# A change to a kernel

A Trainium2 kernel in Tile for eight cores. Each change is traced through the code before it is run; then its result is given, and at the end why.

## The inputs

From the reference program:

~~~python
kernel_name = 'mk_vit_tower_cls_d1_tok_img768_r4_ffe6b0'
~~~

The reference program's inputs, by name, type and shape, before any split over the cores:

~~~text
x: bfloat16 [8, 3, 128, 128]
cls_tok: bfloat16 [1, 1, 192]
L0_tok_W: bfloat16 [768, 192]
L0_tok_b: bfloat16 [192]
L0_tok_positions: bfloat16 [1, 192, 14, 14]
L0_tok_cls_embedding: bfloat16 [1, 1, 192]
L0_attn_Wqr: bfloat16 [192, 192]
L0_attn_Wqi: bfloat16 [192, 192]
L0_attn_Wkr: bfloat16 [192, 192]
L0_attn_Wki: bfloat16 [192, 192]
L0_attn_Wv: bfloat16 [192, 192]
L0_ffn_attn_q: bfloat16 [4, 192, 768]
L0_ffn_attn_k: bfloat16 [4, 192, 768]
L0_ffn_attn_v: bfloat16 [4, 192, 768]
L0_ffn_attn_o: bfloat16 [4, 768, 192]
L0_ffn_ffn_wi: bfloat16 [4, 192, 768]
L0_ffn_ffn_wo: bfloat16 [4, 768, 192]
L0_ffn_ln1: bfloat16 [4, 192]
L0_ffn_ln2: bfloat16 [4, 192]
L0_ffn_ln_f: bfloat16 [192]
L0_ffn_rel_emb: bfloat16 [32, 12]
L0_ffn_gate_w: bfloat16 [2, 192, 8]
L0_ffn_moe_w1: bfloat16 [2, 8, 192, 768]
L0_ffn_moe_w2: bfloat16 [2, 8, 768, 192]
~~~

## The kernel

This version passes the check below.

~~~python
import ml_dtypes
import numpy as np
import concourse.bass as bass
from concourse import mybir
BF = mybir.dt.bfloat16
F32 = mybir.dt.float32
AF = mybir.ActivationFunctionType
OP = mybir.AluOpType
AX = mybir.AxisListType
ET = mybir.EngineType
N = 66
D = 192
H = 12
L = 4
E = 8
FF = 768
NEG_BUCKETS = [0, 1, 2, 3, 4, 5, 6, 7, 8, 8, 8, 8, 9, 9, 9, 9, 10, 10, 10, 10, 10, 10, 10] + [11] * 9 + [12] * 14 + [13] * 18 + [14] * 2
POS_BUCKETS = [0] + [b + 16 for b in NEG_BUCKETS[1:]]
def input_shard_spec():
    return {"x": (("core_a", "core_b", "hbm"), None, None, None)}
def _consts():
    oh = np.zeros((32, 262), np.float32)
    for i in range(131):
        d = i - 65
        b = POS_BUCKETS[d] if d >= 0 else NEG_BUCKETS[-d]
        oh[b, i] = 1.0
        oh[b, 131 + 130 - i] = 1.0
    c = np.zeros((128, 268), np.float32)
    c[:, 0:128] = np.eye(128)
    for j in range(N):
        c[j, 128 + N - 1 - j] = 1.0
    c[0, 194] = 1.0
    c[1, 195] = 1.0
    c[2, 196 : 194 + N] = 1.0
    c[0:N, 260:268] = np.arange(8)
    return c.astype(ml_dtypes.bfloat16), oh.astype(ml_dtypes.bfloat16)
def kernel(tc, ins, outs):
    nc = tc.nc
    out = outs[0]
    cst_np, oh_np = _consts()
    cst_d = nc.inline_tensor(cst_np, name="cst")
    oh_d = nc.inline_tensor(oh_np, name="oh")
    idf_d = nc.inline_tensor(np.eye(96, dtype=np.float32), name="idf")
    scr = nc.dram_tensor("bias_scr", [12, 262], BF)
    with (
        tc.tile_pool(name="w", bufs=1) as wp,
        tc.tile_pool(name="lw", bufs=3) as lwp,
        tc.tile_pool(name="mw", bufs=8) as mwp,
        tc.tile_pool(name="sb", bufs=2) as sp,
        tc.tile_pool(name="ph", bufs=1, space=bass.MemoryType.PSUM) as php,
        tc.tile_pool(name="pw", bufs=1, space=bass.MemoryType.PSUM) as pwp,
        tc.tile_pool(name="pa", bufs=6, space=bass.MemoryType.PSUM) as pap,
    ):
        with tc.manual_schedule(engines={ET.PE, ET.Activation, ET.DVE, ET.Pool, ET.SP}):
            mine = _body(tc, nc, ins, scr, cst_d, oh_d, idf_d, wp, lwp, mwp, sp, php, pwp, pap)
        every = mwp.tile([33, 8, 2 * D], BF, name="every", tag="w1")
        with tc.collective(replica_groups=[list(range(8))], shared_outs=[every[:]], sems=1) as cc:
            (recv,) = cc.sems
            inc = cc.remote_dma_broadcast_einops(every[:], mine[:], remote_sem=recv, repeat="R p f -> S p R f")
            cc.wait_inc(recv, inc, acquire=[every[:]])
        nc.sync.dma_start(out=out[:, :, :].rearrange("r (p s) f -> p r (s f)", s=2), in_=every[:])
def _body(tc, nc, ins, scr, cst_d, oh_d, idf_d, wp, lwp, mwp, sp, php, pwp, pap):
    V, S, G, T = nc.vector, nc.scalar, nc.gpsimd, nc.tensor
    def ps(shape, dt=F32):
        return pap.tile(shape, dt, name="pa", tag="pa")
    def wt(shape, name, dt=BF):
        return wp.tile(shape, dt, name=name)
    def st(shape, name, dt=F32):
        return sp.tile(shape, dt, name=name, tag=name)
    def mm(o, lhsT, rhs, start=False, stop=True):
        T.matmul(o, lhsT, rhs, start=start, stop=stop, skip_group_check=True)
    x2 = wt([96, 1032], "x2")
    xin = ins["x"]
    def load_x(r, c, eng):
        eng.dma_start(
            out=x2[r * 48 + c * 16 : r * 48 + (c + 1) * 16, 8 - 8 * r : 1032 - 8 * r].rearrange("p (a w) -> p a w", a=8),
            in_=xin[0, c, :, :].rearrange("(a i) w -> i a w", i=16),
        )
    wtok = wt([96, 8, D], "wtok")
    wtv = ins["L0_tok_W"][:, :].rearrange("(p r j) d -> r p j d", j=8, r=2)
    cst = wt([128, 268], "cst_sb")
    posf = wt([96, 2, 14, 14], "posf")
    rows = wt([3, D], "rows")
    relb = wt([32, H], "relb")
    oh = wt([32, 262], "oh_sb")
    lnr = wt([9, D], "lnr")
    idf = wt([96, 96], "idf_sb", F32)
    for c in range(3):
        load_x(0, c, nc.sync)
    for c in range(3):
        load_x(1, c, nc.scalar)
    nc.sync.dma_start(out=wtok[0:48], in_=wtv[0])
    nc.scalar.dma_start(out=wtok[48:96], in_=wtv[1])
    nc.sync.dma_start(out=cst[:], in_=cst_d[:])
    nc.scalar.dma_start(out=posf[:], in_=ins["L0_tok_positions"][0].rearrange("(c p) a b -> p c a b", p=96))
    aw = {}
    for i, nm in enumerate(("Wqr", "Wqi", "Wkr", "Wki", "Wv")):
        aw[nm] = wt([96, 2, D], "aw" + nm)
        (nc.sync, nc.scalar)[i == 1].dma_start(out=aw[nm][:], in_=ins["L0_attn_" + nm][:, :].rearrange("(c p) d -> p c d", p=96))
    S.preload_act_table_set("natural_log_exp_and_others")
    G.dma_start(out=rows[0:1, :], in_=ins["cls_tok"][0, :, :])
    G.dma_start(out=rows[1:2, :], in_=ins["L0_tok_cls_embedding"][0, :, :])
    G.dma_start(out=rows[2:3, :], in_=ins["L0_tok_b"][:].unsqueeze(0))
    G.dma_start(out=relb[:], in_=ins["L0_ffn_rel_emb"][:, :])
    G.dma_start(out=oh[:], in_=oh_d[:])
    G.dma_start(out=lnr[0:4, :], in_=ins["L0_ffn_ln1"][:, :])
    G.dma_start(out=lnr[4:8, :], in_=ins["L0_ffn_ln2"][:, :])
    G.dma_start(out=lnr[8:9, :], in_=ins["L0_ffn_ln_f"][:].unsqueeze(0))
    G.dma_start(out=idf[:], in_=idf_d[:])
    gw = {}
    for m in range(2):
        gw[2 * m + 1] = wt([96, 2, E], f"gw{m}")
        G.dma_start(out=gw[2 * m + 1][:], in_=ins["L0_ffn_gate_w"][m].rearrange("(c p) e -> p c e", p=96))
    wq, wk, wv, wo, wi, wf = [], [], [], [], [], []
    w1, w2 = {}, {}
    for l in range(L):
        for lst, nm, key in ((wq, "wq", "attn_q"), (wk, "wk", "attn_k"), (wv, "wv", "attn_v")):
            t = lwp.tile([96, 2, FF], BF, name=f"{nm}{l}", tag=nm)
            nc.sync.dma_start(out=t[:], in_=ins["L0_ffn_" + key][l].rearrange("(c p) f -> p c f", p=96))
            lst.append(t)
        t = lwp.tile([128, 6, D], BF, name=f"wo{l}", tag="wo")
        nc.sync.dma_start(out=t[:], in_=ins["L0_ffn_attn_o"][l].rearrange("(t p) d -> p t d", p=128))
        wo.append(t)
        t = lwp.tile([96, 2, FF], BF, name=f"wi{l}", tag="wi")
        nc.sync.dma_start(out=t[:], in_=ins["L0_ffn_ffn_wi"][l].rearrange("(c p) f -> p c f", p=96))
        wi.append(t)
        t = lwp.tile([128, 3, 2 * D], BF, name=f"wf{l}", tag="wf")
        nc.sync.dma_start(out=t[:], in_=ins["L0_ffn_ffn_wo"][l].rearrange("(t p s) d -> p t (s d)", p=128, s=2))
        wf.append(t)
        if l in (1, 3):
            m = l // 2
            w1[l], w2[l] = [], []
            for e in range(0, E, 2):
                a = mwp.tile([96, 2, 2, FF], BF, name=f"w1_{m}_{e}", tag="w1")
                b = mwp.tile([128, 2, 3, 2 * D], BF, name=f"w2_{m}_{e}", tag="w2")
                nc.sync.dma_start(out=a[:], in_=ins["L0_ffn_moe_w1"][m, e : e + 2].rearrange("e (c p) f -> p e c f", p=96))
                nc.sync.dma_start(out=b[:], in_=ins["L0_ffn_moe_w2"][m, e : e + 2].rearrange("e (t p s) d -> p e t (s d)", p=128, s=2))
                w1[l] += [a[:, 0], a[:, 1]]
                w2[l] += [b[:, 0], b[:, 1]]
    ident = cst[:, 0:128]
    i66 = cst[0:N, 0:N]
    i96 = cst[0:96, 0:96]
    anti = cst[0:N, 128 : 128 + N]
    sel = cst[0:3, 194 : 194 + N]
    ones = wt([96, 128], "ones")
    V.memset(ones[:], 1.0)
    epst = {}
    for e_ in (1e-5, 1e-6, 1e-11):
        t = wt([128, 1], f"eps{len(epst)}", F32)
        V.memset(t[:], e_)
        epst[e_] = t
    kbd4 = wt([128, 3, 4, N], "kbd4")
    V.memset(kbd4[:], 0.0)
    vm = wt([N, 2, 672], "vm")
    V.memset(vm[:], 0.0)
    ob = wt([N, 672], "ob")
    G.memset(ob[:], 0.0)
    G.memset(ob[:].rearrange("p (i w) -> p i w", w=112)[:, :, 0:16], 1.0)
    kbd, vbd = [], []
    for i in range(2):
        kbd.append(wt([128, 6, 2, N], f"kbd{i}"))
        vbd.append(wt([N, 6, 2, 128], f"vbd{i}"))
    G.memset(kbd[0][:], 0.0)
    G.memset(vbd[0][:], 0.0)
    e01 = wt([N, 2, 128], "e01")
    G.memset(e01[:], 0.0)
    G.memset(e01[:, 0, 0:64], 1.0)
    G.memset(e01[:, 1, 64:128], 1.0)
    posc = wt([96, 2, 14, 8], "posc")
    posr = wt([96, 2, 8, 8], "posr")
    pcv = posc[:].rearrange("p c a (b g) -> p (c a) b g", g=4)
    pfv = posf[:].rearrange("p c a (b g) -> p (c a) b g", g=7)
    V.tensor_copy(out=pcv[:, :, :, 0:1], in_=pfv[:, :, :, 0:1])
    V.tensor_copy(out=pcv[:, :, :, 1:4], in_=pfv[:, :, :, 1:6:2])
    psrc = posc[:].rearrange("p c (b a) g -> p (c b) a g", a=7)
    pdst = posr[:].rearrange("p c (b a) g -> p (c b) a g", a=4)
    V.tensor_copy(out=pdst[:, :, 0:1, :], in_=psrc[:, :, 0:1, :])
    V.tensor_copy(out=pdst[:, :, 1:4, :], in_=psrc[:, :, 1:6:2, :])
    hT0 = php.tile([96, 2, N], F32, name="hT", tag="hT")
    for j in range(8):
        for c in range(2):
            mm(hT0[:, c, 2:N], wtok[:, j, c * 96 : (c + 1) * 96], x2[:, 8 + j : 8 + j + 1009 : 16], start=(j == 0 and c == 0))
    for c in range(2):
        mm(hT0[:, c, 2:N], i96, posr[:, c].rearrange("p a b -> p (a b)"))
    for c in range(2):
        mm(hT0[:, c, :], rows[:, c * 96 : (c + 1) * 96], sel)
    wQ1 = wt([96, 2, H, 32], "wQ1")
    wQ2 = wt([96, 2, H, 32], "wQ2")
    wK1 = wt([96, 2, H, 32], "wK1")
    wVT = wt([96, 2, D], "wVT")
    def transp(nm):
        tp = ps([96, 2, D], BF)
        for c in range(2):
            for o in range(2):
                T.transpose(tp[:, c, o * 96 : (o + 1) * 96], aw[nm][:, o, c * 96 : (c + 1) * 96], i96)
        return tp, tp[:].rearrange("p c (h d) -> p c h d", d=16)
    def chain(ssum, parts, eps, scale, nm, cols=N):
        lg = st([parts, cols], "lg" + nm)
        S.activation(lg[:], ssum, AF.Ln, bias=epst[eps][0:parts, :], scale=scale)
        rs = st([parts, cols], "rs" + nm)
        S.activation(rs[:], lg[:], AF.Exp, scale=-0.5)
        return rs
    def mean_sub(hb, raw, dt, nm):
        ms = ps([96, N])
        for c in range(2):
            mm(ms[:], ones[:, 0:96], hb[:, c, :], start=(c == 0))
        hc = st([96, 2, N], "hc" + nm, dt)
        V.scalar_tensor_tensor(hc[:], ms[:].unsqueeze(1).to_broadcast([96, 2, N]), -1.0 / D, raw[:], op0=OP.mult, op1=OP.add)
        return hc
    def sumsq(sq):
        ss = ps([128, N])
        for c in range(2):
            mm(ss[:], ones[:], sq[:, c, :], start=(c == 0))
        return ss
    raw0 = sp.tile([96, 2, N], F32, name="raw0", tag="raw0", bufs=1)
    S.copy(raw0[:], hT0[:])
    hb = st([96, 2, N], "hb", BF)
    V.tensor_copy(out=hb[:], in_=hT0[:])
    tp, tpv = transp("Wqr")
    V.tensor_copy(out=wQ1[:, :, :, 0:16], in_=tpv)
    S.mul(wQ2[:, :, :, 16:32], tpv, -1.0)
    hcb = mean_sub(hb, raw0, BF, "a")
    sq = st([96, 2, N], "sq", BF)
    S.activation(sq[:], hcb[:], AF.Square)
    tp, tpv = transp("Wqi")
    V.tensor_copy(out=wQ1[:, :, :, 16:32], in_=tpv)
    S.copy(wQ2[:, :, :, 0:16], tpv)
    ss = ps([128, N])
    for c in range(2):
        mm(ss[:], ones[:], sq[:, c, :], start=(c == 0))
    ssc = ps([N, 1])
    for c in range(2):
        mm(ssc[:], sq[:, c, :], ones[:, 0:1], start=(c == 0))
    tpk, tpkv = transp("Wkr")
    V.tensor_copy(out=wK1[:, :, :, 0:16], in_=tpkv)
    rs = chain(ss[:], 128, 1e-5, 1.0 / D, "")
    rsc = chain(ssc[:], N, 1e-5, 1.0 / D, "c", 1)
    tpk, tpkv = transp("Wki")
    V.tensor_copy(out=wK1[:, :, :, 16:32], in_=tpkv)
    def proj(w, t, c):
        return w[:, c].rearrange("p h d -> p (h d)")[:, t * 128 : (t + 1) * 128]
    k1p = ps([128, 3, N])
    for t in range(3):
        for c in range(2):
            mm(k1p[:, t, :], proj(wK1, t, c), hcb[:, c, :], start=(t == 0 and c == 0))
    for i in range(4):
        sl = slice(i * 32, (i + 1) * 32)
        V.tensor_tensor(kbd4[sl, :, i, :], k1p[sl, :, :], rs[sl, :].unsqueeze(1).to_broadcast([32, 3, N]), op=OP.mult)
    q12p = ps([128, 6, N])
    for i, w in enumerate((wQ1, wQ2)):
        for t in range(3):
            for c in range(2):
                mm(q12p[:, i * 3 + t, :], proj(w, t, c), hcb[:, c, :], start=(i == 0 and t == 0 and c == 0))
    q12 = wt([128, 6, N], "q12")
    S.copy(q12[:], q12p[:])
    tp, _ = transp("Wv")
    S.copy(wVT[:], tp[:])
    lnw_f = wt([96, 2, 9], "lnw_f", F32)
    biasR = wt([N, H, N], "biasR")
    biasT = wt([N, H, N], "biasT")
    srp, sip, zt, szt = [], [], [], []
    parts = (((0, 0, 4), (1, 0, 2)), ((1, 2, 4), (2, 0, 4)))
    for g in range(2):
        pr = []
        for o in (0, 3):
            p_ = ps([N, 6, N])
            col = 0
            for t, a, b in parts[g]:
                mm(p_[:, col : col + b - a, :], q12[:, o + t, :], kbd4[:, t, a:b, :], start=(col == 0))
                col += b - a
            pr.append(p_)
        s1 = st([N, 6, N], "s1")
        S.activation(s1[:], pr[0][:], AF.Square, scale=rsc[:])
        s2 = st([N, 6, N], "s2")
        S.activation(s2[:], pr[1][:], AF.Square, scale=rsc[:])
        z = s1
        V.scalar_tensor_tensor(z[:].rearrange("p a b -> p (a b)"), s1[:].rearrange("p a b -> p (a b)"), 1.6e-17, s2[:].rearrange("p a b -> p (a b)"), op0=OP.max, op1=OP.add)
        zt.append((s1, s2))
        if g == 0:
            v0p = ps([N, D])
            for c in range(2):
                mm(v0p[:], hcb[:, c, :], wVT[:, c, :], start=(c == 0))
            for c in range(2):
                V.tensor_scalar_mul(
                    vm[:, c, :].rearrange("p (i w) -> p i w", w=112)[:, :, 0:16],
                    v0p[:, c * 96 : (c + 1) * 96].rearrange("p (i d) -> p i d", d=16),
                    rsc[:],
                )
    sds = []
    for g in range(2):
        sc, lz = zt[g]
        S.activation(lz[:], sc[:], AF.Ln, scale=0.0625)
        S.activation(sc[:], lz[:], AF.Exp, scale=0.5)
        mx = st([N, 6], "mx")
        V.tensor_reduce(mx[:], sc[:], axis=AX.X, op=OP.max)
        sd = st([N, 6, N], "sd", BF)
        V.tensor_tensor(sd[:], sc[:], mx[:].unsqueeze(2).to_broadcast([N, 6, N]), op=OP.subtract)
        sds.append(sd)
    tb_ps = ps([12, 262])
    T.matmul(tb_ps[:], relb[:], oh[:], start=True, stop=True)
    tb = wt([12, 262], "tb")
    V.tensor_copy(out=tb[:], in_=tb_ps[:])
    G.dma_start(out=scr[:, :], in_=tb[:])
    scr_t = scr[:, :].tensor
    G.dma_start(out=biasR[:], in_=bass.AP(scr_t, 0, [[1, N], [262, H], [1, N]]))
    G.dma_start(out=biasT[:], in_=bass.AP(scr_t, 131, [[1, N], [262, H], [1, N]]))
    G.memset(kbd[1][:], 0.0)
    G.memset(vbd[1][:], 0.0)
    lnp = ps([96, 2, 10], BF)
    for c in range(2):
        T.transpose(lnp[:, c, 0:9], lnr[:, c * 96 : (c + 1) * 96], ident[0:9, 0:9])
    V.tensor_copy(out=lnw_f[:], in_=lnp[:, :, 0:9])
    iota8 = wt([N, 8], "iota8", F32)
    V.tensor_copy(out=iota8[:], in_=cst[0:N, 260:268])
    h1 = wt([96, 2, N], "h1", F32)
    hb = st([96, 2, N], "hb", BF)
    for g in range(2):
        tq = ps([N, 6, N], BF)
        for j in range(6):
            T.transpose(tq[:, j, :], sds[g][:, j, :], i66)
        pt = st([N, 6, N], "pt", BF)
        S.activation(pt[:], tq[:], AF.Exp)
        sm = ps([96, N])
        for j in range(6):
            mm(sm[:], ob[:, j * 96 : (j + 1) * 96], pt[:, j, :], start=(j == 0))
        cx = ps([96, N])
        for j in range(6):
            mm(cx[:], vm[:, g, j * 96 : (j + 1) * 96], pt[:, j, :], start=(j == 0))
        lg = st([96, N], "lg0")
        S.activation(lg[:], sm[:], AF.Ln)
        rc = st([96, N], "rc0")
        S.activation(rc[:], lg[:], AF.Exp, scale=-1.0)
        cn = st([96, N], "cn0")
        V.tensor_tensor(cn[:], cx[:], rc[:], op=OP.mult)
        V.tensor_tensor(h1[:, g, :], cn[:], raw0[:, g, :], op=OP.add)
        V.tensor_copy(out=hb[:, g, :], in_=h1[:, g, :])
    hc = mean_sub(hb, h1, F32, "b")
    hT = php.tile([96, 2, N], F32, name="hT", tag="hT")
    hres = wt([96, 2, N], "hres", F32)
    def lnb(col):
        return lnw_f[:, :, col : col + 1].to_broadcast([96, 2, N])
    def bc(rs, n, parts=128):
        return rs[0:parts, :].unsqueeze(1).to_broadcast([parts, n, N])
    def up(w, nx, t, pst, n_, start):
        for c in range(2):
            mm(pst[:, n_, :], w[:, c, t * 128 : (t + 1) * 128], nx[:, c, :], start=(start and c == 0))
    def upf(w, nx, t, pst, n_, start):
        o = (t // 2) * 256 + t % 2
        for c in range(2):
            mm(pst[:, n_, :], w[:, c, o : o + 255 : 2], nx[:, c, :], start=(start and c == 0))
    def down(w, act, t, n_):
        for c in range(2):
            mm(hT[:, c, :], w[:, t, c * 96 : (c + 1) * 96], act[:, n_, :])
    def downf(w, act, t, n_):
        for c in range(2):
            o = (t % 2) * D + c * 96
            mm(hT[:, c, :], w[:, t // 2, o : o + 96], act[:, n_, :])
    for l in range(L):
        src = hc if l == 0 else hT
        kb, vb = kbd[l % 2], vbd[l % 2]
        hw = st([96, 2, N], "hw", BF)
        V.tensor_tensor(hw[:], src[:], lnb(l), op=OP.mult)
        sq = st([96, 2, N], "sq", BF)
        S.activation(sq[:], src[:], AF.Square)
        ss = ps([128, N])
        qp = ps([128, 6, N])
        kp = ps([128, 6, N])
        for t in range(3):
            up(wq[l], hw, t, qp, t, t == 0)
        for c in range(2):
            mm(ss[:], ones[:], sq[:, c, :], start=(c == 0))
        if l == 0:
            rs = chain(ss[:], 128, 1e-11, (1.0 + 1e-6) / D, "")
            rln = chain(ss[0:96, :], 96, 1e-5, 1.0 / D, "n")
        else:
            rs = chain(ss[:], 128, 1e-6, 1.0 / D, "")
        nx = st([96, 2, N], "nx", BF)
        G.tensor_tensor(nx[:], hw[:], bc(rs, 2, 96), op=OP.mult)
        if l == 0:
            G.tensor_tensor(hres[:], hc[:], bc(rln, 2, 96), op=OP.mult)
        for t in range(3):
            up(wk[l], hw, t, kp, t, t == 0)
        for t in range(3, 6):
            up(wq[l], hw, t, qp, t, False)
        for t in range(3, 6):
            up(wk[l], hw, t, kp, t, False)
        q = st([128, 6, N], "q", BF)
        for g in range(2):
            gs = slice(3 * g, 3 * g + 3)
            V.tensor_tensor(q[:, gs, :], qp[:, gs, :], bc(rs, 3), op=OP.mult)
            for hh in range(2):
                hs = slice(hh * 64, (hh + 1) * 64)
                V.tensor_tensor(kb[hs, gs, hh, :], kp[hs, gs, :], rs[hs, :].unsqueeze(1).to_broadcast([64, 3, N]), op=OP.mult)
        vps = [ps([N, 3, 2, 64]) for _ in range(2)]
        sps = [ps([N, 6, N])]
        mm(sps[0][:], anti, biasR[:, 0:6, :], start=True)
        def vproj(f):
            for c in range(2):
                mm(vps[f][:], nx[:, c, :], wv[l][:, c, f * 384 : (f + 1) * 384], start=(c == 0))
            S.copy(vb[:, f * 3 : (f + 1) * 3, 0, 0:64], vps[f][:, :, 0, :])
            S.copy(vb[:, f * 3 : (f + 1) * 3, 1, 64:128], vps[f][:, :, 1, :])
        vproj(0)
        for j in range(3):
            mm(sps[0][:, 2 * j : 2 * j + 2, :], q[:, j, :], kb[:, j])
        sps.append(ps([N, 6, N]))
        mm(sps[1][:], anti, biasR[:, 6:12, :], start=True)
        for j in range(3):
            mm(sps[1][:, 2 * j : 2 * j + 2, :], q[:, 3 + j, :], kb[:, 3 + j])
        ngs = []
        for g in range(2):
            ng = st([N, 6], "ng", BF)
            V.tensor_reduce(ng[:], sps[g][:], axis=AX.X, op=OP.max, negate=True)
            ngs.append(ng)
        stp = []
        for g in range(2):
            s_ = ps([N, 6, N])
            mm(s_[:], anti, biasT[:, g * 6 : (g + 1) * 6, :], start=True)
            for j in range(6):
                h = g * 6 + j
                mm(s_[:, j, :], kb[:, h // 2, h % 2, :], q[:, h // 2, :])
            stp.append(s_)
            if g == 0:
                vproj(1)
                for j in range(6):
                    mm(s_[:, j, :], ngs[0][:, j : j + 1].to_broadcast([N, N]), i66)
        for j in range(6):
            mm(stp[1][:, j, :], ngs[1][:, j : j + 1].to_broadcast([N, N]), i66)
        if l == 0:
            T.matmul(hT[:], idf[:], hres[:], start=True, stop=True, skip_group_check=True)
        pts = []
        for g in range(2):
            pt = st([N, 6, N], "pt", BF)
            S.activation(pt[:], stp[g][:], AF.Exp)
            pts.append(pt)
        cxs, css = [], []
        for g in range(2):
            pt = pts[g]
            sm = ps([128, 3, N])
            ptv = pt[:].rearrange("p (t a) q -> p t a q", a=2)
            for a in range(2):
                mm(sm[:], e01[:, a, :], ptv[:, :, a, :], start=(a == 0))
            cx = ps([128, 3, N])
            for j in range(6):
                h = g * 6 + j
                mm(cx[:, j // 2, :], vb[:, h // 2, h % 2, :], pt[:, j, :], start=(j == 0))
            lg = st([128, 3, N], "lg2")
            S.activation(lg[:], sm[:], AF.Ln)
            rc = st([128, 3, N], "rc2")
            S.activation(rc[:], lg[:], AF.Exp, scale=-1.0)
            cs = st([128, 3, N], "cs", BF)
            V.tensor_tensor(cs[:], cx[:], rc[:], op=OP.mult)
            css.append(cs)
        for g in range(2):
            for j in range(3):
                down(wo[l], css[g], g * 3 + j, j)
        moe = l in (1, 3)
        sq = st([96, 2, N], "sq", BF)
        S.activation(sq[:], hT[:], AF.Square)
        ha = st([128, 6, N], "ha", BF)
        if not moe:
            hw = st([96, 2, N], "hw", BF)
            V.tensor_tensor(hw[:], hT[:], lnb(4 + l), op=OP.mult)
            ss = ps([128, N])
            hps = [ps([128, 3, N]) for _ in range(2)]
            for t in range(3):
                upf(wi[l], hw, t, hps[0], t, t == 0)
            for c in range(2):
                mm(ss[:], ones[:], sq[:, c, :], start=(c == 0))
            rs = chain(ss[:], 128, 1e-6, 1.0 / D, "")
            for t in range(3):
                upf(wi[l], hw, 3 + t, hps[1], t, t == 0)
            for g in range(2):
                V.scalar_tensor_tensor(ha[:, 3 * g : 3 * g + 3, :], hps[g][:], 0.0, bc(rs, 3), op0=OP.max, op1=OP.mult)
            for t in range(6):
                downf(wf[l], ha, t, t)
            continue
        ss = ps([128, N])
        for c in range(2):
            mm(ss[:], ones[:], sq[:, c, :], start=(c == 0))
        rs = chain(ss[:], 128, 1e-6, 1.0 / D, "")
        S.preload_act_table_set("gelu_and_others")
        nx = st([96, 2, N], "nx", BF)
        for c in range(2):
            V.scalar_tensor_tensor(nx[:, c, :], hT[:, c, :], lnw_f[:, c, 4 + l : 5 + l], rs[0:96, :], op0=OP.mult, op1=OP.mult)
        gp = ps([N, E])
        for c in range(2):
            mm(gp[:], nx[:, c, :], gw[l][:, c, :], start=(c == 0))
        t8 = st([N, 8], "t8")
        V.max(t8[:], gp[:])
        ix = st([N, 8], "ix", mybir.dt.uint32)
        V.max_index(ix[:], t8[:], gp[:])
        hps = [ps([128, 3, N]) for _ in range(2)]
        for g in range(2):
            for t in range(3):
                upf(wi[l], nx, 3 * g + t, hps[g], t, t == 0)
        dl = st([N, 1], "dl")
        V.tensor_tensor(dl[:], t8[:, 0:1], t8[:, 1:2], op=OP.subtract)
        ixf = st([N, 2], "ixf")
        G.tensor_copy(out=ixf[:], in_=ix[:, 0:2])
        th = st([N, 1], "th")
        S.activation(th[:], dl[:], AF.Tanh, scale=0.5)
        V.tensor_scalar_max(ha[:, 0:3, :], hps[0][:], 0.0)
        g2 = st([N, 2], "g2")
        V.tensor_scalar(g2[:, 0:1], th[:], 0.5, 0.5, op0=OP.mult, op1=OP.add)
        V.tensor_scalar(g2[:, 1:2], th[:], -0.5, 0.5, op0=OP.mult, op1=OP.add)
        ca = st([N, E], "ca")
        V.tensor_scalar(ca[:], iota8[:], ixf[:, 0:1], g2[:, 0:1], op0=OP.is_equal, op1=OP.mult)
        cb = st([N, E], "cb")
        V.tensor_scalar(cb[:], iota8[:], ixf[:, 1:2], g2[:, 1:2], op0=OP.is_equal, op1=OP.mult)
        cw = st([N, E], "cw", BF)
        V.tensor_tensor(cw[:], ca[:], cb[:], op=OP.add)
        V.tensor_scalar_max(ha[:, 3:6, :], hps[1][:], 0.0)
        cwb = sp.tile([128, E, N], BF, name="cwb", tag="cwb", bufs=1)
        hes, ges = {}, {}
        def w1e(e):
            hp = ps([128, 6, N])
            for t in range(6):
                upf(w1[l][e], nx, t, hp, t, t == 0)
            ge = sp.tile([128, 6, N], BF, name="ge", tag="ge", bufs=4)
            S.activation(ge[:], hp[:], AF.Gelu)
            ges[e] = ge
        def w2e(e):
            gg = sp.tile([128, 6, N], BF, name="gg", tag="gg", bufs=3)
            V.tensor_tensor(gg[:], ges[e][:], cwb[:, e, :].unsqueeze(1).to_broadcast([128, 6, N]), op=OP.mult)
            for t in range(6):
                downf(w2[l][e], gg, t, t)
        w1e(0)
        w1e(1)
        for t in range(6):
            downf(wf[l], ha, t, t)
        for f in range(2):
            cp = ps([128, 4, N])
            for e in range(4):
                mm(cp[:, e, :], cw[:, f * 4 + e : f * 4 + e + 1].to_broadcast([N, 128]), i66, start=(e == 0))
            V.tensor_copy(out=cwb[:, f * 4 : f * 4 + 4, :], in_=cp[:])
        w1e(2)
        for e in range(E):
            w2e(e)
            if e + 3 < E:
                w1e(e + 3)
            if e + 3 == E - 1:
                S.preload_act_table_set("natural_log_exp_and_others")
    sq = st([96, 2, N], "sq", BF)
    S.activation(sq[:], hT[:], AF.Square)
    ss = sumsq(sq)
    fo = sp.tile([96, 2, N], F32, name="fo", tag="fo", bufs=1)
    V.tensor_tensor(fo[:], hT[:], lnb(8), op=OP.mult)
    rs = chain(ss[:], 128, 1e-6, 1.0 / D, "")
    f2 = sp.tile([96, 2, N], F32, name="f2", tag="f2", bufs=1)
    V.tensor_tensor(f2[:], fo[:], bc(rs, 2, 96), op=OP.mult)
    fb = st([96, 2, N], "fb", BF)
    V.tensor_tensor(fb[:], f2[:], h1[:], op=OP.add)
    ot = ps([33, 2, D], BF)
    for s_ in range(2):
        for c in range(2):
            T.transpose(ot[:, s_, c * 96 : (c + 1) * 96], fb[:, c, s_ : N : 2], i96)
    mine = wt([33, 2 * D], "mine")
    V.tensor_copy(out=mine[:], in_=ot[:].rearrange("p a d -> p (a d)"))
    return mine
~~~

## The check

Each version is built for the chip and then run in the instruction-level simulator with its race detector on. The run must end, and the outputs must be finite and agree with the reference within bounds. A version can fail by a data race, a semaphore race, a deadlock, NaN or inf, wrong values, a read of memory that it has not written, or a refusal by the build. The simulator fills memory that was never written with NaN and refuses most reads of bytes that still belong to an earlier tile. Tile gives a tile its slot at its first write; tiles of one tag take their slots in the order in which the code first writes them, while other ready work may be reordered; a deadlock over slots is found when the kernel is built.

## Change 1, to the kernel above

~~~diff
--- before.py
+++ after.py
@@ -76,7 +76,8 @@
             out=x2[r * 48 + c * 16 : r * 48 + (c + 1) * 16, 8 - 8 * r : 1032 - 8 * r].rearrange("p (a w) -> p a w", a=8),
             in_=xin[0, c, :, :].rearrange("(a i) w -> i a w", i=16),
         )
-    wtok = wt([96, 8, D], "wtok")
+    wtok_t = wt([96, 8 * D + 32], "wtok")
+    wtok = wtok_t[:, 0 : 8 * D].rearrange("p (j d) -> p j d", d=D)
     wtv = ins["L0_tok_W"][:, :].rearrange("(p r j) d -> r p j d", j=8, r=2)
     cst = wt([128, 268], "cst_sb")
     posf = wt([96, 2, 14, 14], "posf")
@@ -85,24 +86,30 @@
     oh = wt([32, 262], "oh_sb")
     lnr = wt([9, D], "lnr")
     idf = wt([96, 96], "idf_sb", F32)
-    for c in range(3):
-        load_x(0, c, nc.sync)
-    for c in range(3):
-        load_x(1, c, nc.scalar)
+    aw = {nm: wt([96, 2, D], "aw" + nm) for nm in ("Wqr", "Wqi", "Wkr", "Wki", "Wv")}
+    def load_aw(nm, eng):
+        eng.dma_start(out=aw[nm][:], in_=ins["L0_attn_" + nm][:, :].rearrange("(c p) d -> p c d", p=96))
+    load_x(0, 0, nc.sync)
+    load_x(1, 0, nc.scalar)
+    load_x(0, 2, G)
+    load_x(0, 1, nc.sync)
+    load_x(1, 1, nc.scalar)
+    load_x(1, 2, G)
     nc.sync.dma_start(out=wtok[0:48], in_=wtv[0])
     nc.scalar.dma_start(out=wtok[48:96], in_=wtv[1])
     nc.sync.dma_start(out=cst[:], in_=cst_d[:])
     nc.scalar.dma_start(out=posf[:], in_=ins["L0_tok_positions"][0].rearrange("(c p) a b -> p c a b", p=96))
-    aw = {}
-    for i, nm in enumerate(("Wqr", "Wqi", "Wkr", "Wki", "Wv")):
-        aw[nm] = wt([96, 2, D], "aw" + nm)
-        (nc.sync, nc.scalar)[i == 1].dma_start(out=aw[nm][:], in_=ins["L0_attn_" + nm][:, :].rearrange("(c p) d -> p c d", p=96))
+    load_aw("Wkr", nc.sync)
+    load_aw("Wqr", nc.scalar)
+    load_aw("Wki", nc.sync)
+    load_aw("Wqi", nc.sync)
+    load_aw("Wv", nc.sync)
     S.preload_act_table_set("natural_log_exp_and_others")
+    G.dma_start(out=relb[:], in_=ins["L0_ffn_rel_emb"][:, :])
+    G.dma_start(out=oh[:], in_=oh_d[:])
     G.dma_start(out=rows[0:1, :], in_=ins["cls_tok"][0, :, :])
     G.dma_start(out=rows[1:2, :], in_=ins["L0_tok_cls_embedding"][0, :, :])
     G.dma_start(out=rows[2:3, :], in_=ins["L0_tok_b"][:].unsqueeze(0))
-    G.dma_start(out=relb[:], in_=ins["L0_ffn_rel_emb"][:, :])
-    G.dma_start(out=oh[:], in_=oh_d[:])
     G.dma_start(out=lnr[0:4, :], in_=ins["L0_ffn_ln1"][:, :])
     G.dma_start(out=lnr[4:8, :], in_=ins["L0_ffn_ln2"][:, :])
     G.dma_start(out=lnr[8:9, :], in_=ins["L0_ffn_ln_f"][:].unsqueeze(0))
@@ -113,37 +120,53 @@
         G.dma_start(out=gw[2 * m + 1][:], in_=ins["L0_ffn_gate_w"][m].rearrange("(c p) e -> p c e", p=96))
     wq, wk, wv, wo, wi, wf = [], [], [], [], [], []
     w1, w2 = {}, {}
-    for l in range(L):
+    biasR = wt([N, H, N], "biasR")
+    biasT = wt([N, H, N], "biasT")
+    tb = wt([12, 262], "tb")
+    def padded(pool, name, tag, n):
+        t = pool.tile([128, n + 32], BF, name=name, tag=tag)
+        G.memset(t[:, n : n + 32], 0.0)
+        return t
+    def load_layer(l):
         for lst, nm, key in ((wq, "wq", "attn_q"), (wk, "wk", "attn_k"), (wv, "wv", "attn_v")):
             t = lwp.tile([96, 2, FF], BF, name=f"{nm}{l}", tag=nm)
             nc.sync.dma_start(out=t[:], in_=ins["L0_ffn_" + key][l].rearrange("(c p) f -> p c f", p=96))
             lst.append(t)
-        t = lwp.tile([128, 6, D], BF, name=f"wo{l}", tag="wo")
-        nc.sync.dma_start(out=t[:], in_=ins["L0_ffn_attn_o"][l].rearrange("(t p) d -> p t d", p=128))
+        t = padded(lwp, f"wo{l}", "wo", 6 * D)
+        nc.sync.dma_start(out=t[:, 0 : 6 * D].rearrange("p (t d) -> p t d", d=D), in_=ins["L0_ffn_attn_o"][l].rearrange("(t p) d -> p t d", p=128))
         wo.append(t)
+        if l == 0:
+            scr_t = scr[:, :].tensor
+            nc.sync.dma_start(out=biasR[:], in_=bass.AP(scr_t, 0, [[1, N], [262, H], [1, N]]))
+            nc.sync.dma_start(out=biasT[:], in_=bass.AP(scr_t, 131, [[1, N], [262, H], [1, N]]))
         t = lwp.tile([96, 2, FF], BF, name=f"wi{l}", tag="wi")
         nc.sync.dma_start(out=t[:], in_=ins["L0_ffn_ffn_wi"][l].rearrange("(c p) f -> p c f", p=96))
         wi.append(t)
-        t = lwp.tile([128, 3, 2 * D], BF, name=f"wf{l}", tag="wf")
-        nc.sync.dma_start(out=t[:], in_=ins["L0_ffn_ffn_wo"][l].rearrange("(t p s) d -> p t (s d)", p=128, s=2))
+        t = padded(lwp, f"wf{l}", "wf", 6 * D)
+        nc.sync.dma_start(out=t[:, 0 : 6 * D].rearrange("p (t x) -> p t x", t=3), in_=ins["L0_ffn_ffn_wo"][l].rearrange("(t p s) d -> p t (s d)", p=128, s=2))
         wf.append(t)
-        if l in (1, 3):
-            m = l // 2
-            w1[l], w2[l] = [], []
-            for e in range(0, E, 2):
-                a = mwp.tile([96, 2, 2, FF], BF, name=f"w1_{m}_{e}", tag="w1")
-                b = mwp.tile([128, 2, 3, 2 * D], BF, name=f"w2_{m}_{e}", tag="w2")
-                nc.sync.dma_start(out=a[:], in_=ins["L0_ffn_moe_w1"][m, e : e + 2].rearrange("e (c p) f -> p e c f", p=96))
-                nc.sync.dma_start(out=b[:], in_=ins["L0_ffn_moe_w2"][m, e : e + 2].rearrange("e (t p s) d -> p e t (s d)", p=128, s=2))
-                w1[l] += [a[:, 0], a[:, 1]]
-                w2[l] += [b[:, 0], b[:, 1]]
+    def load_moe(l):
+        m = l // 2
+        w1[l], w2[l] = [], []
+        for e in range(0, E, 2):
+            a = mwp.tile([96, 2, 2, FF], BF, name=f"w1_{m}_{e}", tag="w1")
+            b = padded(mwp, f"w2_{m}_{e}", "w2", 12 * D)
+            nc.sync.dma_start(out=a[:], in_=ins["L0_ffn_moe_w1"][m, e : e + 2].rearrange("e (c p) f -> p e c f", p=96))
+            nc.sync.dma_start(out=b[:, 0 : 12 * D].rearrange("p (e t x) -> p e t x", e=2, t=3), in_=ins["L0_ffn_moe_w2"][m, e : e + 2].rearrange("e (t p s) d -> p e t (s d)", p=128, s=2))
+            w1[l] += [a[:, 0], a[:, 1]]
+            w2[l] += [b[:, 0 : 6 * D + 32], b[:, 6 * D : 12 * D + 32]]
     ident = cst[:, 0:128]
     i66 = cst[0:N, 0:N]
     i96 = cst[0:96, 0:96]
     anti = cst[0:N, 128 : 128 + N]
     sel = cst[0:3, 194 : 194 + N]
-    ones = wt([96, 128], "ones")
-    V.memset(ones[:], 1.0)
+    ones_t = wt([128, 512], "ones")
+    V.memset(ones_t[:], 1.0)
+    ones = ones_t[0:96, 0:128]
+    wrm = pwp.tile([128, 512], F32, name="wrm")
+    def warm(n):
+        for _ in range(n):
+            T.matmul(wrm[:], ones_t[:, 0:128], ones_t[:], start=True, stop=True)
     epst = {}
     for e_ in (1e-5, 1e-6, 1e-11):
         t = wt([128, 1], f"eps{len(epst)}", F32)
@@ -153,6 +176,7 @@
     V.memset(kbd4[:], 0.0)
     vm = wt([N, 2, 672], "vm")
     V.memset(vm[:], 0.0)
+    V.memset(wtok_t[:, 8 * D :], 0.0)
     ob = wt([N, 672], "ob")
     G.memset(ob[:], 0.0)
     G.memset(ob[:].rearrange("p (i w) -> p i w", w=112)[:, :, 0:16], 1.0)
@@ -160,8 +184,8 @@
     for i in range(2):
         kbd.append(wt([128, 6, 2, N], f"kbd{i}"))
         vbd.append(wt([N, 6, 2, 128], f"vbd{i}"))
-    G.memset(kbd[0][:], 0.0)
-    G.memset(vbd[0][:], 0.0)
+        G.memset(kbd[i][:], 0.0)
+        G.memset(vbd[i][:], 0.0)
     e01 = wt([N, 2, 128], "e01")
     G.memset(e01[:], 0.0)
     G.memset(e01[:, 0, 0:64], 1.0)
@@ -176,10 +200,12 @@
     pdst = posr[:].rearrange("p c (b a) g -> p (c b) a g", a=4)
     V.tensor_copy(out=pdst[:, :, 0:1, :], in_=psrc[:, :, 0:1, :])
     V.tensor_copy(out=pdst[:, :, 1:4, :], in_=psrc[:, :, 1:6:2, :])
-    hT0 = php.tile([96, 2, N], F32, name="hT", tag="hT")
+    hT0_t = php.tile([128, 2, N], F32, name="hT", tag="hT")
+    hT0 = hT0_t[0:96]
+    warm(7)
     for j in range(8):
         for c in range(2):
-            mm(hT0[:, c, 2:N], wtok[:, j, c * 96 : (c + 1) * 96], x2[:, 8 + j : 8 + j + 1009 : 16], start=(j == 0 and c == 0))
+            mm(hT0_t[:, c, 2:N], wtok_t[:, j * D + c * 96 : j * D + c * 96 + 128], x2[:, 8 + j : 8 + j + 1009 : 16], start=(j == 0 and c == 0))
     for c in range(2):
         mm(hT0[:, c, 2:N], i96, posr[:, c].rearrange("p a b -> p (a b)"))
     for c in range(2):
@@ -201,42 +227,52 @@
         S.activation(rs[:], lg[:], AF.Exp, scale=-0.5)
         return rs
     def mean_sub(hb, raw, dt, nm):
-        ms = ps([96, N])
-        for c in range(2):
-            mm(ms[:], ones[:, 0:96], hb[:, c, :], start=(c == 0))
+        ms = ps([128, N])
+        for c in range(2):
+            mm(ms[:], ones, hb[:, c, :], start=(c == 0))
         hc = st([96, 2, N], "hc" + nm, dt)
-        V.scalar_tensor_tensor(hc[:], ms[:].unsqueeze(1).to_broadcast([96, 2, N]), -1.0 / D, raw[:], op0=OP.mult, op1=OP.add)
+        V.scalar_tensor_tensor(hc[:], ms[0:96, :].unsqueeze(1).to_broadcast([96, 2, N]), -1.0 / D, raw[:], op0=OP.mult, op1=OP.add)
         return hc
     def sumsq(sq):
         ss = ps([128, N])
         for c in range(2):
-            mm(ss[:], ones[:], sq[:, c, :], start=(c == 0))
+            mm(ss[:], ones, sq[:, c, :], start=(c == 0))
         return ss
+    tb_ps = ps([12, 262])
+    T.matmul(tb_ps[:], relb[:], oh[:], start=True, stop=True)
     raw0 = sp.tile([96, 2, N], F32, name="raw0", tag="raw0", bufs=1)
-    S.copy(raw0[:], hT0[:])
     hb = st([96, 2, N], "hb", BF)
-    V.tensor_copy(out=hb[:], in_=hT0[:])
+    V.tensor_copy(out=hb[:], in_=hT0)
+    S.copy(raw0[:], hT0)
+    tp, tpv = transp("Wkr")
+    hcb = mean_sub(hb, raw0, BF, "a")
+    V.tensor_copy(out=wK1[:, :, :, 0:16], in_=tpv)
+    sq = st([96, 2, N], "sq", BF)
+    S.activation(sq[:], hcb[:], AF.Square)
+    tp, tpv = transp("Wki")
+    V.tensor_copy(out=wK1[:, :, :, 16:32], in_=tpv)
+    V.tensor_copy(out=tb[:], in_=tb_ps[:])
+    nc.sync.dma_start(out=scr[:, :], in_=tb[:])
+    load_layer(0)
+    load_layer(1)
+    load_moe(1)
+    load_layer(2)
+    load_layer(3)
+    load_moe(3)
+    ss = ps([128, N])
+    for c in range(2):
+        mm(ss[:], ones, sq[:, c, :], start=(c == 0))
+    ssc = ps([N, 1])
+    for c in range(2):
+        mm(ssc[:], sq[:, c, :], ones[:, 0:1], start=(c == 0))
     tp, tpv = transp("Wqr")
     V.tensor_copy(out=wQ1[:, :, :, 0:16], in_=tpv)
+    rs = chain(ss[:], 128, 1e-5, 1.0 / D, "")
     S.mul(wQ2[:, :, :, 16:32], tpv, -1.0)
-    hcb = mean_sub(hb, raw0, BF, "a")
-    sq = st([96, 2, N], "sq", BF)
-    S.activation(sq[:], hcb[:], AF.Square)
     tp, tpv = transp("Wqi")
     V.tensor_copy(out=wQ1[:, :, :, 16:32], in_=tpv)
     S.copy(wQ2[:, :, :, 0:16], tpv)
-    ss = ps([128, N])
-    for c in range(2):
-        mm(ss[:], ones[:], sq[:, c, :], start=(c == 0))
-    ssc = ps([N, 1])
-    for c in range(2):
-        mm(ssc[:], sq[:, c, :], ones[:, 0:1], start=(c == 0))
-    tpk, tpkv = transp("Wkr")
-    V.tensor_copy(out=wK1[:, :, :, 0:16], in_=tpkv)
-    rs = chain(ss[:], 128, 1e-5, 1.0 / D, "")
     rsc = chain(ssc[:], N, 1e-5, 1.0 / D, "c", 1)
-    tpk, tpkv = transp("Wki")
-    V.tensor_copy(out=wK1[:, :, :, 16:32], in_=tpkv)
     def proj(w, t, c):
         return w[:, c].rearrange("p h d -> p (h d)")[:, t * 128 : (t + 1) * 128]
     k1p = ps([128, 3, N])
@@ -256,8 +292,6 @@
     tp, _ = transp("Wv")
     S.copy(wVT[:], tp[:])
     lnw_f = wt([96, 2, 9], "lnw_f", F32)
-    biasR = wt([N, H, N], "biasR")
-    biasT = wt([N, H, N], "biasT")
     srp, sip, zt, szt = [], [], [], []
     parts = (((0, 0, 4), (1, 0, 2)), ((1, 2, 4), (2, 0, 4)))
     for g in range(2):
@@ -296,16 +330,6 @@
         sd = st([N, 6, N], "sd", BF)
         V.tensor_tensor(sd[:], sc[:], mx[:].unsqueeze(2).to_broadcast([N, 6, N]), op=OP.subtract)
         sds.append(sd)
-    tb_ps = ps([12, 262])
-    T.matmul(tb_ps[:], relb[:], oh[:], start=True, stop=True)
-    tb = wt([12, 262], "tb")
-    V.tensor_copy(out=tb[:], in_=tb_ps[:])
-    G.dma_start(out=scr[:, :], in_=tb[:])
-    scr_t = scr[:, :].tensor
-    G.dma_start(out=biasR[:], in_=bass.AP(scr_t, 0, [[1, N], [262, H], [1, N]]))
-    G.dma_start(out=biasT[:], in_=bass.AP(scr_t, 131, [[1, N], [262, H], [1, N]]))
-    G.memset(kbd[1][:], 0.0)
-    G.memset(vbd[1][:], 0.0)
     lnp = ps([96, 2, 10], BF)
     for c in range(2):
         T.transpose(lnp[:, c, 0:9], lnr[:, c * 96 : (c + 1) * 96], ident[0:9, 0:9])
@@ -314,28 +338,33 @@
     V.tensor_copy(out=iota8[:], in_=cst[0:N, 260:268])
     h1 = wt([96, 2, N], "h1", F32)
     hb = st([96, 2, N], "hb", BF)
+    tqs = []
     for g in range(2):
         tq = ps([N, 6, N], BF)
         for j in range(6):
             T.transpose(tq[:, j, :], sds[g][:, j, :], i66)
+        tqs.append(tq)
+    for g in range(2):
+        tq = tqs[g]
         pt = st([N, 6, N], "pt", BF)
         S.activation(pt[:], tq[:], AF.Exp)
-        sm = ps([96, N])
+        sm = ps([128, N])
         for j in range(6):
-            mm(sm[:], ob[:, j * 96 : (j + 1) * 96], pt[:, j, :], start=(j == 0))
-        cx = ps([96, N])
+            mm(sm[:], ob[:, j * 96 : j * 96 + 128], pt[:, j, :], start=(j == 0))
+        cx = ps([128, N])
         for j in range(6):
-            mm(cx[:], vm[:, g, j * 96 : (j + 1) * 96], pt[:, j, :], start=(j == 0))
+            mm(cx[:], vm[:, g, j * 96 : j * 96 + 128], pt[:, j, :], start=(j == 0))
         lg = st([96, N], "lg0")
-        S.activation(lg[:], sm[:], AF.Ln)
+        S.activation(lg[:], sm[0:96, :], AF.Ln)
         rc = st([96, N], "rc0")
         S.activation(rc[:], lg[:], AF.Exp, scale=-1.0)
         cn = st([96, N], "cn0")
-        V.tensor_tensor(cn[:], cx[:], rc[:], op=OP.mult)
+        V.tensor_tensor(cn[:], cx[0:96, :], rc[:], op=OP.mult)
+        V.tensor_tensor(hb[:, g, :], cn[:], raw0[:, g, :], op=OP.add)
         V.tensor_tensor(h1[:, g, :], cn[:], raw0[:, g, :], op=OP.add)
-        V.tensor_copy(out=hb[:, g, :], in_=h1[:, g, :])
     hc = mean_sub(hb, h1, F32, "b")
-    hT = php.tile([96, 2, N], F32, name="hT", tag="hT")
+    hT_t = php.tile([128, 2, N], F32, name="hT", tag="hT")
+    hT = hT_t[0:96]
     hres = wt([96, 2, N], "hres", F32)
     def lnb(col):
         return lnw_f[:, :, col : col + 1].to_broadcast([96, 2, N])
@@ -350,25 +379,29 @@
             mm(pst[:, n_, :], w[:, c, o : o + 255 : 2], nx[:, c, :], start=(start and c == 0))
     def down(w, act, t, n_):
         for c in range(2):
-            mm(hT[:, c, :], w[:, t, c * 96 : (c + 1) * 96], act[:, n_, :])
+            mm(hT_t[:, c, :], w[:, t * D + c * 96 : t * D + c * 96 + 128], act[:, n_, :])
     def downf(w, act, t, n_):
         for c in range(2):
-            o = (t % 2) * D + c * 96
-            mm(hT[:, c, :], w[:, t // 2, o : o + 96], act[:, n_, :])
+            o = t * D + c * 96
+            mm(hT_t[:, c, :], w[:, o : o + 128], act[:, n_, :])
     for l in range(L):
-        src = hc if l == 0 else hT
+        src = hc[:] if l == 0 else hT
         kb, vb = kbd[l % 2], vbd[l % 2]
+        sq = st([96, 2, N], "sq", BF)
+        S.activation(sq[:], src, AF.Square)
         hw = st([96, 2, N], "hw", BF)
-        V.tensor_tensor(hw[:], src[:], lnb(l), op=OP.mult)
-        sq = st([96, 2, N], "sq", BF)
-        S.activation(sq[:], src[:], AF.Square)
+        V.tensor_tensor(hw[:], src, lnb(l), op=OP.mult)
         ss = ps([128, N])
-        qp = ps([128, 6, N])
-        kp = ps([128, 6, N])
+        qk = [ps([128, 2, 3, N]) for _ in range(2)]
+        warm(2)
+        for c in range(2):
+            mm(ss[:], ones, sq[:, c, :], start=(c == 0))
         for t in range(3):
-            up(wq[l], hw, t, qp, t, t == 0)
-        for c in range(2):
-            mm(ss[:], ones[:], sq[:, c, :], start=(c == 0))
+            up(wq[l], hw, t, qk[0][:, 0], t, t == 0)
+        for t in range(3):
+            up(wk[l], hw, t, qk[0][:, 1], t, False)
+        for t in range(3):
+            up(wq[l], hw, 3 + t, qk[1][:, 0], t, t == 0)
         if l == 0:
             rs = chain(ss[:], 128, 1e-11, (1.0 + 1e-6) / D, "")
             rln = chain(ss[0:96, :], 96, 1e-5, 1.0 / D, "n")
@@ -378,30 +411,30 @@
         G.tensor_tensor(nx[:], hw[:], bc(rs, 2, 96), op=OP.mult)
         if l == 0:
             G.tensor_tensor(hres[:], hc[:], bc(rln, 2, 96), op=OP.mult)
-        for t in range(3):
-            up(wk[l], hw, t, kp, t, t == 0)
-        for t in range(3, 6):
-            up(wq[l], hw, t, qp, t, False)
-        for t in range(3, 6):
-            up(wk[l], hw, t, kp, t, False)
         q = st([128, 6, N], "q", BF)
-        for g in range(2):
-            gs = slice(3 * g, 3 * g + 3)
-            V.tensor_tensor(q[:, gs, :], qp[:, gs, :], bc(rs, 3), op=OP.mult)
-            for hh in range(2):
-                hs = slice(hh * 64, (hh + 1) * 64)
-                V.tensor_tensor(kb[hs, gs, hh, :], kp[hs, gs, :], rs[hs, :].unsqueeze(1).to_broadcast([64, 3, N]), op=OP.mult)
+        V.tensor_tensor(q[:, 0:3, :], qk[0][:, 0], bc(rs, 3), op=OP.mult)
+        for hh in range(2):
+            hs = slice(hh * 64, (hh + 1) * 64)
+            V.tensor_tensor(kb[hs, 0:3, hh, :], qk[0][hs, 1], rs[hs, :].unsqueeze(1).to_broadcast([64, 3, N]), op=OP.mult)
+        V.tensor_tensor(q[:, 3:6, :], qk[1][:, 0], bc(rs, 3), op=OP.mult)
+        kp1 = ps([128, 3, N])
         vps = [ps([N, 3, 2, 64]) for _ in range(2)]
         sps = [ps([N, 6, N])]
+        warm(1)
         mm(sps[0][:], anti, biasR[:, 0:6, :], start=True)
+        for t in range(3):
+            up(wk[l], nx, 3 + t, kp1, t, t == 0)
+        for hh in range(2):
+            hs = slice(hh * 64, (hh + 1) * 64)
+            S.copy(kb[hs, 3:6, hh, :], kp1[hs])
         def vproj(f):
             for c in range(2):
                 mm(vps[f][:], nx[:, c, :], wv[l][:, c, f * 384 : (f + 1) * 384], start=(c == 0))
             S.copy(vb[:, f * 3 : (f + 1) * 3, 0, 0:64], vps[f][:, :, 0, :])
             S.copy(vb[:, f * 3 : (f + 1) * 3, 1, 64:128], vps[f][:, :, 1, :])
-        vproj(0)
         for j in range(3):
             mm(sps[0][:, 2 * j : 2 * j + 2, :], q[:, j, :], kb[:, j])
+        vproj(0)
         sps.append(ps([N, 6, N]))
         mm(sps[1][:], anti, biasR[:, 6:12, :], start=True)
         for j in range(3):
@@ -420,13 +453,13 @@
                 mm(s_[:, j, :], kb[:, h // 2, h % 2, :], q[:, h // 2, :])
             stp.append(s_)
             if g == 0:
-                vproj(1)
                 for j in range(6):
                     mm(s_[:, j, :], ngs[0][:, j : j + 1].to_broadcast([N, N]), i66)
+        vproj(1)
         for j in range(6):
             mm(stp[1][:, j, :], ngs[1][:, j : j + 1].to_broadcast([N, N]), i66)
         if l == 0:
-            T.matmul(hT[:], idf[:], hres[:], start=True, stop=True, skip_group_check=True)
+            T.matmul(hT, idf[:], hres[:], start=True, stop=True, skip_group_check=True)
         pts = []
         for g in range(2):
             pt = st([N, 6, N], "pt", BF)
@@ -455,28 +488,30 @@
                 down(wo[l], css[g], g * 3 + j, j)
         moe = l in (1, 3)
         sq = st([96, 2, N], "sq", BF)
-        S.activation(sq[:], hT[:], AF.Square)
+        S.activation(sq[:], hT, AF.Square)
         ha = st([128, 6, N], "ha", BF)
         if not moe:
             hw = st([96, 2, N], "hw", BF)
-            V.tensor_tensor(hw[:], hT[:], lnb(4 + l), op=OP.mult)
+            V.tensor_tensor(hw[:], hT, lnb(4 + l), op=OP.mult)
             ss = ps([128, N])
             hps = [ps([128, 3, N]) for _ in range(2)]
+            warm(2)
+            for c in range(2):
+                mm(ss[:], ones, sq[:, c, :], start=(c == 0))
             for t in range(3):
                 upf(wi[l], hw, t, hps[0], t, t == 0)
-            for c in range(2):
-                mm(ss[:], ones[:], sq[:, c, :], start=(c == 0))
             rs = chain(ss[:], 128, 1e-6, 1.0 / D, "")
             for t in range(3):
                 upf(wi[l], hw, 3 + t, hps[1], t, t == 0)
             for g in range(2):
                 V.scalar_tensor_tensor(ha[:, 3 * g : 3 * g + 3, :], hps[g][:], 0.0, bc(rs, 3), op0=OP.max, op1=OP.mult)
+            warm(2)
             for t in range(6):
                 downf(wf[l], ha, t, t)
             continue
         ss = ps([128, N])
         for c in range(2):
-            mm(ss[:], ones[:], sq[:, c, :], start=(c == 0))
+            mm(ss[:], ones, sq[:, c, :], start=(c == 0))
         rs = chain(ss[:], 128, 1e-6, 1.0 / D, "")
         S.preload_act_table_set("gelu_and_others")
         nx = st([96, 2, N], "nx", BF)
@@ -541,10 +576,10 @@
             if e + 3 == E - 1:
                 S.preload_act_table_set("natural_log_exp_and_others")
     sq = st([96, 2, N], "sq", BF)
-    S.activation(sq[:], hT[:], AF.Square)
+    S.activation(sq[:], hT, AF.Square)
     ss = sumsq(sq)
     fo = sp.tile([96, 2, N], F32, name="fo", tag="fo", bufs=1)
-    V.tensor_tensor(fo[:], hT[:], lnb(8), op=OP.mult)
+    V.tensor_tensor(fo[:], hT, lnb(8), op=OP.mult)
     rs = chain(ss[:], 128, 1e-6, 1.0 / D, "")
     f2 = sp.tile([96, 2, N], F32, name="f2", tag="f2", bufs=1)
     V.tensor_tensor(f2[:], fo[:], bc(rs, 2, 96), op=OP.mult)
~~~

### Trace

1. The diff, hunk by hunk.
- `wtok_t` is [96, 1568], with a view `wtok`. The x, `aw`, `relb` and `oh` loads are reordered over the SP, Activation and Pool queues.
- `biasR`, `biasT` and `tb` are declared earlier. `padded` makes [128, n+32] tiles for tags `wo`, `wf` (3 slots) and `w2` (8 slots), with a `G.memset` of the pad. Loading is split into `load_layer` and `load_moe`.
- `ones_t` is [128, 512]. `wrm` takes pool `pw`, and `warm(n)` is added.
- `kbd[1]` and `vbd[1]` are cleared early.
- `hT0_t` and `hT_t` have 128 partitions (tag `hT`, one slot).
- `tb_ps`, the `Wkr` and `Wki` transposes and the `scr` write move forward. The loads for all four layers are issued after them.
- The first attention uses 128-column weights and both `tq` tiles up front.
- The layer replaces `qp`/`kp` by `qk` and `kp1`, moves `vproj`, and adds `warm` calls.

2. Widened slices. For `wtok_t` the last one starts at 7*192+96 = 1440 and ends at 1568, the tile's end. `V.memset(wtok_t[:, 8 * D :], 0.0)` writes the tail before the matmuls. In `down`/`downf` t=5, c=1 ends at 1056+128 = 1184 = 6*192+32. An even expert's slice runs 32 columns into the odd expert, which the same DMA loads. An odd expert's slice ends at 2336, the width of `b`. For `ob` and `vm` the last slice is 480 to 608, inside 672. All are in range.

3. PSUM space: `ph` 1 + `pw` 1 + `pa` 6 = 8 banks. `wrm` is 512 fp32 = one bank, and `qk[0]` is 396 fp32 = 1584 bytes, also one bank. In `qk[0]` only the q matmul at t=0, c=0 has start. The k columns are disjoint, so their cleared bits make them overwrite. This fits and accumulates properly.

4. SBUF is near its limit, so bytes per partition are added with 32-byte rounding.
- `w`: 41408.
- `sb`: two-slot tags 2*13120 = 26240, plus `raw0`, `cwb`, `fo`, `f2` 2688, `ge` 3200, `gg` 2400.
- `lw`: 3*(4*3072 + 2*2368) = 51072.
- `mw`: 8*6144 + 8*4672 = 86528.
- Total: 213536. Before the change it was 1728 less (768 + 64 + 384 + 512), that is 211808.

The Trainium skill's SBUF page gives 224 KiB less 16 KiB, about 208 KiB = 212992. By this count the new total is 544 bytes over. The excess is smaller than what the second slots of tags used once would account for (`hca`, `hcb`, `lgn`, `rsn`, `fb` and others). Whether those are reserved is not shown, so a refusal is possible but not established.

5. Bias round trip. `tb` is written by VectorE, then `nc.sync.dma_start(out=scr[:, :], in_=tb[:])` precedes both reads, which sit inside `load_layer(0)`. The tracked dependency on `scr` orders the reads after the write. `relb` and `oh` are loaded before `T.matmul(tb_ps[:], relb[:], oh[:]...)`. This closes.

6. Partitions 96 to 127 of `hT_t`. `T.matmul(hT, idf[:], hres[:], start=True...)` covers 96 partitions, so three quadrants are cleared. `down` then writes 128 partitions without start. The PSUM page of the Trainium skill states that start clears only the quadrants written, so quadrant 3 keeps the bits set by `hT0_t` in columns 2 to 65. Those elements accumulate onto the old tile's values. Nothing reads these rows, as every reader takes `hT` = `hT_t[0:96]`, but the accumulation itself touches earlier-tile bytes. That makes a later-stage suspicion, first met at layer 0's `down`.

7. PSUM slots in a layer. The first writes go `ss`, `qk0`, `qk1`, `sps0`, `kp1`, `vps0`, then `sps1`, `stp0`, `stp1` and `vps1`, for which `ss` (free after the chain), `qk0`, `qk1` and `sps0` (freed by the `ngs` reduce) can make room. Each release comes from VectorE or ScalarE instructions that do not follow the waiting matmul. There is no cycle here. `kp1` uses `nx`, already scaled by `rs`, so the plain `S.copy` has the right scale.

8. Weight slots: who performs the first write of each tile now? In `padded` it is `G.memset(t[:, n : n + 32], 0.0)`, on Pool. Tag `wo` has three slots. `load_layer(0)`, `(1)` and `(2)` give `wo0`, `wo1`, `wo2` slots 0, 1, 2. `load_layer(3)` creates `wo3`, whose memset needs slot 0, so it waits for the last reader of `wo0`: `down(wo[l], css[g], ...)` in layer 0. Before the change this slot wait belonged to a `nc.sync` DMA, and no layer arithmetic is on SP.

9. Does anything on Pool after that memset lead to the last reader of `wo0`? All four `load_layer` calls stand before the layer loop. In layer 0 comes `G.tensor_tensor(nx[:], hw[:], bc(rs, 2, 96), op=OP.mult)`, and after it `hres`. `nx` feeds `up(wk[l], nx, 3 + t, kp1, ...)` and `vproj`, whose `vb` feeds `cx`, then `cs`, then `down(wo[0], ...)`.

10. Can Pool pass over the memset? The body is under `tc.manual_schedule(engines={ET.PE, ET.Activation, ET.DVE, ET.Pool, ET.SP})`, which names Pool, so Pool keeps the written order. The GPSIMD queue is a strict FIFO as well. The cycle is: memset of `wo3` waits for `down` of `wo0`; `down` waits for `cs`; `cs` waits for `vb`; `vb` waits for `nx`; `nx` stands behind the memset on Pool. It closes on every timing.

11. The remaining pads. `wf3` has the same shape: its memset needs `wf0`, read by layer 0's `downf`. `w2` has 4+4 = 8 tiles for 8 slots, so no wait. On SP, `wq3` waits for `wq0`, and only loads and the final `out` store follow it, so SP is harmless. The early `kbd`/`vbd` memsets wait for nothing.

12. Ranking. The Pool cycle over `wo` slot 0 is certain from the printed order and is a deadlock over slots, found at the build. The space total could refuse the kernel even earlier, yet it rests on rounding and an approximate limit. The quadrant 3 accumulation would only be reached in a run. The forecast is a deadlock.

Verdict before the run: it deadlocks (chance of passing: 4 in 100).

### Result

The version was refused by the build.

~~~text
ValueError: Not enough space for pool "sb" with 33.71875 kb per partition, max_allocated=0 in MemoryType.SB. There was 33.03125 kb per partition left
Pool allocated at kernel.py:60
~~~

## Trying a fix

Step 4 found it: its 34528 bytes for `sb` are the message's 33.71875 kb; 33.03125 kb is 33824, so 704 are missing. Pads cost 896. Unpadded tiles with 96-column final slices also remove step 10's memset; a 128-column `idf` answers step 6; single-slot `hca`, `hcb` restore headroom.

~~~diff
--- before.py
+++ after.py
@@ -41,5 +41,5 @@
     cst_d = nc.inline_tensor(cst_np, name="cst")
     oh_d = nc.inline_tensor(oh_np, name="oh")
-    idf_d = nc.inline_tensor(np.eye(96, dtype=np.float32), name="idf")
+    idf_d = nc.inline_tensor(np.eye(96, 128, dtype=np.float32), name="idf")
     scr = nc.dram_tensor("bias_scr", [12, 262], BF)
     with (
@@ -86,5 +86,5 @@
     oh = wt([32, 262], "oh_sb")
     lnr = wt([9, D], "lnr")
-    idf = wt([96, 96], "idf_sb", F32)
+    idf = wt([96, 128], "idf_sb", F32)
     aw = {nm: wt([96, 2, D], "aw" + nm) for nm in ("Wqr", "Wqi", "Wkr", "Wki", "Wv")}
     def load_aw(nm, eng):
@@ -125,7 +125,5 @@
     tb = wt([12, 262], "tb")
     def padded(pool, name, tag, n):
-        t = pool.tile([128, n + 32], BF, name=name, tag=tag)
-        G.memset(t[:, n : n + 32], 0.0)
-        return t
+        return pool.tile([128, n], BF, name=name, tag=tag)
     def load_layer(l):
         for lst, nm, key in ((wq, "wq", "attn_q"), (wk, "wk", "attn_k"), (wv, "wv", "attn_v")):
@@ -155,5 +153,5 @@
             nc.sync.dma_start(out=b[:, 0 : 12 * D].rearrange("p (e t x) -> p e t x", e=2, t=3), in_=ins["L0_ffn_moe_w2"][m, e : e + 2].rearrange("e (t p s) d -> p e t (s d)", p=128, s=2))
             w1[l] += [a[:, 0], a[:, 1]]
-            w2[l] += [b[:, 0 : 6 * D + 32], b[:, 6 * D : 12 * D + 32]]
+            w2[l] += [b[:, 0 : 6 * D], b[:, 6 * D : 12 * D]]
     ident = cst[:, 0:128]
     i66 = cst[0:N, 0:N]
@@ -231,5 +229,5 @@
         for c in range(2):
             mm(ms[:], ones, hb[:, c, :], start=(c == 0))
-        hc = st([96, 2, N], "hc" + nm, dt)
+        hc = sp.tile([96, 2, N], dt, name="hc" + nm, tag="hc" + nm, bufs=1)
         V.scalar_tensor_tensor(hc[:], ms[0:96, :].unsqueeze(1).to_broadcast([96, 2, N]), -1.0 / D, raw[:], op0=OP.mult, op1=OP.add)
         return hc
@@ -380,9 +378,12 @@
     def down(w, act, t, n_):
         for c in range(2):
-            mm(hT_t[:, c, :], w[:, t * D + c * 96 : t * D + c * 96 + 128], act[:, n_, :])
+            o = t * D + c * 96
+            m = min(128, 6 * D - o)
+            mm(hT_t[0:m, c, :], w[:, o : o + m], act[:, n_, :])
     def downf(w, act, t, n_):
         for c in range(2):
             o = t * D + c * 96
-            mm(hT_t[:, c, :], w[:, o : o + 128], act[:, n_, :])
+            m = min(128, 6 * D - o)
+            mm(hT_t[0:m, c, :], w[:, o : o + m], act[:, n_, :])
     for l in range(L):
         src = hc[:] if l == 0 else hT
@@ -460,5 +461,5 @@
             mm(stp[1][:, j, :], ngs[1][:, j : j + 1].to_broadcast([N, N]), i66)
         if l == 0:
-            T.matmul(hT, idf[:], hres[:], start=True, stop=True, skip_group_check=True)
+            T.matmul(hT_t[:], idf[:], hres[:], start=True, stop=True, skip_group_check=True)
         pts = []
         for g in range(2):
~~~

Dropping 14 pads of 64 bytes and adding 128 for `idf` leaves 34592 bytes; `sb` falls by 832 to 33696, so 896 remain. The DMAs on SP become the first writers of `wo3` and `wf3`, and no layer arithmetic waits behind them. The 128-column start matmul covers quadrant 3. The remaining risk is a fault elsewhere in the large change, such as the never-read `wrm` or the reordered PSUM tiles; passing is likely. Chance of passing: 80 in 100.

The patched version passed the check.

The run confirms that the patched version builds and passes the check; it was not run on a chip. It cures the shortage; by the count, the dropped pads alone or the single slots of `hca` and `hcb` alone would have covered the 704 bytes, so the run does not show that both are needed. The slot cycle and the quadrant 3 accumulation were never run, so it does not show either that those two faults needed a cure. Given up are the 128-column final slices, at the end of even experts too. The 768 bytes that `ones_t` gained were another place to save.

## Why change 1 failed

Each tag reserves `bufs` slots of its largest tile, and all SBUF pools open together must fit; this comes from the code and the message. "sb" did not grow: it is merely the last SBUF pool opened. Before the change the total of 211808 lay 1024 under the 212832 that the message leaves, and that margin had protected these lines.

On a chip. The build refuses this version, so no program exists and nothing reaches a chip.

The trace in hindsight. Step 4 had the total but let it go. It summed "sb" exactly and then wrote "Whether those are reserved is not shown" about second slots of tags used once. The code had `tile_pool(name="sb", bufs=2)` with `tag=name` in `st`, and a tag holds `bufs` slots however often it is used. The excess of 544 was measured against 212992, a limit given only as about 208 KiB.

Step 12 then ranked the slot cycle first, although its own words say that the space total could refuse the kernel earlier. The refusal came at the allocation of "sb", before any schedule.

The Pool cycle of steps 8 to 10 was not run. The patched version does not have it: `padded` no longer issues a `G.memset`, so a DMA on SP writes `wo3` and `wf3` first. The quadrant 3 accumulation of step 6, also not run, is gone too: `T.matmul(hT_t[:], idf[:], hres[:], start=True` with the 128-column `idf` starts all 128 partitions.

To carry over. When a change widens tiles in a nearly full SBUF, multiply each growth by the tag's slots, count every tag at its full `bufs`, and let a total over the approximate limit outrank faults that need a built schedule.
